# Decayed linear attention plus state-space mixing, then a 64-expert routed feed-forward

A Trainium2 kernel in raw Bass, and a series of changes to it. Each change is traced through the code, then its result is given.

The kernel runs three phases on hand-placed engine queues: `mixers` loops over `B` = 4 sequences, `experts` over 64 experts in pairs of slots, and `combine` over 16 token tiles. In `mixers` the tensor engine fills eight PSUM banks in the fixed order of `USES`, and `filled` and `drained` count each bank's uses. The base kernel adds `HEAD` = 1 to every `drained` counter and to `routed` and `spread` before the loop, and the matching waits add `HEAD` too. Data passes through four DRAM scratch tensors, `bc_dram` inside `mixers` and the other three between phases, with DMA semaphores counting 16 per transfer. `Chain` numbers an engine's own steps so that a later instruction can wait for its predecessors' results.

## The inputs

The reference program's inputs, by name, type and shape:

~~~text
x: float32 [4, 512, 512]
ctx_1024: float32 [4, 512, 256]
L0_attn_Wq: float32 [512, 512]
L0_attn_Wk: float32 [512, 512]
L0_attn_Wv: float32 [512, 512]
L0_attn_Wo: float32 [512, 512]
L0_attn_rms_w: float32 [512]
L0_xattn_in_proj_w: float32 [512, 256]
L0_xattn_conv_w: float32 [512, 1, 4]
L0_xattn_conv_b: float32 [512]
L0_xattn_x_proj_w: float32 [48, 512]
L0_xattn_dt_proj_w: float32 [512, 16]
L0_xattn_dt_proj_b: float32 [512]
L0_xattn_A_log: float32 [512, 16]
L0_xattn_D: float32 [512]
L0_ffn_router_weight: float32 [64, 512]
L0_ffn_gate_up_proj: float32 [64, 512, 384]
L0_ffn_down_proj: float32 [64, 192, 512]
~~~

## The kernel

This version passes the check below. Parts that the changes do not touch are left out, as marked.

~~~python
from contextlib import ExitStack
import numpy as np
import concourse.bass as bass
from concourse import mybir
F32 = mybir.dt.float32
I32 = mybir.dt.int32
ALU = mybir.AluOpType
ACT = mybir.ActivationFunctionType
AX = mybir.AxisListType
P = 128
B, T, D = 4, 512, 512
NT = T // P
KD = D // P
HEADS, HD = 16, 32
GROUPS = D // P
HPG = HEADS // GROUPS
ROT = HD // 4
CTX = 256
KC = CTX // P
INNER, STATE, RANK, TAPS = 512, 16, 16, 4
MI = INNER // P
NG = 4
EXPERTS, TOPK, CAP, HID = 64, 8, 256, 192
CJ = CAP // P
SLOTS = EXPERTS * CAP
NTOK = B * T
TILES = NTOK // P
EPS = 1e-5
C_ID = 0
C_TRI = C_ID + P
C_BD = C_TRI + P
C_ROTA = C_BD + P
C_ROTB = C_ROTA + NT * 2 * ROT
C_QD = C_ROTB + NT * 2 * ROT
C_KD = C_QD + HEADS
C_RC = C_KD + HEADS
C_SLOT = C_RC + GROUPS
C_TRASH = C_SLOT + EXPERTS
C_TOK = C_TRASH + NT * TOPK
C_END = C_TOK + NT
USES = {
# ... lines 42 to 45 left out
           + ([f"U{c}"] if c < NT - 1 else [])] + [f"aT{NT - 1}", "logits"],
    "S1": [n for c in range(NT) for n in [f"r1_{c}"] + ([f"wo{c - 1}"] if c else []) + [f"r3_{c}"]] + [f"wo{NT - 1}", "pos"],
}
for _m in range(MI):
    USES[f"Y{_m}"] = [f"in{_m}", f"dt{_m}", f"y{_m}"]
BANK_OF = {use: (bank, n) for bank, uses in USES.items() for n, use in enumerate(uses)}
HEAD = 1
VECTOR_STEPS, SCALAR_STEPS, POOL_STEPS = 68, 5, 9
def wait(eng, sem, value):
    if isinstance(value, int) and value <= 0:
        return
    eng.wait_ge(sem, value)
def pause(eng, spare):
    eng.tensor_tensor(spare[:, 0:1], spare[:, 1:2], spare[:, 1:2], ALU.mult)
class Chain:
    def __init__(self, eng, sem, base=0):
        self.eng, self.sem, self.base, self.n = eng, sem, base, 0
    def step(self, instruction):
        instruction.then_inc(self.sem, 1)
        self.n += 1
    def settle(self):
        self.eng.wait_ge(self.sem, self.base + self.n)
def build(nc, x, ctx, wq, wk, wv, wo, rms_w, in_w, conv_w, conv_b, xp_w, dt_w, dt_b, a_log, d_skip,
          router, gate_up, down, consts, dmask, out, scratch="Internal"):
    bc_dram = nc.dram_tensor("bc_rows", [B, 2 * STATE, T], F32, kind=scratch).ap()
    x2_dram = nc.dram_tensor("x2_rows", [NTOK, D], F32, kind=scratch).ap()
    table_dram = nc.dram_tensor("slot_table", [2 * SLOTS, 1], I32, kind=scratch).ap()
    ye_dram = nc.dram_tensor("expert_rows", [SLOTS, D], F32, kind=scratch).ap()
    with ExitStack() as whole:
        def keep(name, shape, dt=F32):
            return whole.enter_context(nc.sbuf_tensor(name, shape, dt))
        cs = keep("cs", [P, C_END])
        slot_idx = keep("slot_idx", [P, TILES, TOPK], I32)
        slot_w = keep("slot_w", [P, TILES, TOPK])
        half = keep("half", [P, NT])
        spare = [keep(f"spare{i}", [P, 3]) for i in range(2)]
        ident = cs[:, C_ID:C_ID + P]
        mixers(nc, x, ctx, wq, wk, wv, wo, rms_w, in_w, conv_w, conv_b, xp_w, dt_w, dt_b, a_log, d_skip,
               router, consts, dmask, bc_dram, x2_dram, table_dram, cs, ident, slot_idx, slot_w, half, spare)
        experts(nc, gate_up, down, x2_dram, table_dram, ye_dram, ident, spare)
        combine(nc, x2_dram, ye_dram, out, slot_idx, slot_w, half, spare)
def mixers(nc, x, ctx, wq, wk, wv, wo, rms_w, in_w, conv_w, conv_b, xp_w, dt_w, dt_b, a_log, d_skip,
           router, consts, dmask_in, bc_dram, x2_dram, table_dram, cs, ident, slot_idx, slot_w, half, spare):
    with ExitStack() as mem:
        def sb(name, shape, dt=F32):
            return mem.enter_context(nc.sbuf_tensor(name, shape, dt))
        def sem(name):
            return mem.enter_context(nc.semaphore(name))
        bank = {n: mem.enter_context(nc.psum_tensor(f"bank_{n}", [P, 512], F32)) for n in USES}
# ... lines 95 to 99 left out
        rT = sb("rT", [P, KD, EXPERTS])
        dmask = sb("dmask", [P, HPG, GROUPS * P])
        conv_c = sb("conv_c", [P, MI, TAPS])
        vecs = sb("vecs", [P, 4 * MI])
# ... lines 104 to 145 left out
        ctxT = h
        zero_i = kv[:, :, :].rearrange("p a b -> p (a b)")[:, 0:SLOTS // P].bitcast(I32)
        flat_pr = pr[:, :, :, :].rearrange("p a b c -> p (a b c)")
        lsm, prob, mask = (flat_pr[:, n * NT * EXPERTS:(n + 1) * NT * EXPERTS].rearrange("p (j e) -> p j e", j=NT)
                           for n in range(3))
        acc = dbu[:, 0, :, :]
        ex = dbu[:, 0, :, :]
        ln = dbu[:, 1, :, :]
        lin = h
# ... lines 155 to 159 left out
        tmp2 = rot[:, :, :, :, :].rearrange("p a h b c -> p (a h b c)")[:, D:2 * D]
        hot = h[:, :, :].rearrange("p a b -> p (a b)").rearrange("p (j k e) -> p (j k) e", j=NT, k=TOPK)
        setup(nc, wq, wk, wv, wo, rms_w, in_w, conv_w, conv_b, xp_w, dt_w, dt_b, a_log, d_skip, router,
              consts, dmask_in, table_dram, cs, ident, half, spare, wqkv, wo_sb, in_wT, xp_wT, dt_wT, rT, dmask,
              conv_c, vecs, rms_c, a_sc, ones, xin, da, bmat, cmat, x1, prev, tok_f, spill_f, zero_i, bank)
        filled = {n: sem(f"filled_{n}") for n in USES}
        drained = {n: sem(f"drained_{n}") for n in USES}
        ctx_loaded = sem("ctx_loaded")
        x_loaded = [sem(f"x_loaded{i}") for i in range(2)]
        bc_stored = sem("bc_stored")
        bc_loaded = [sem(f"bc_loaded{i}") for i in range(2)]
        x2_stored = sem("x2_stored")
        scattered = sem("scattered")
        spread = sem("spread")
        convolved = sem("convolved")
        u_ready = sem("u_ready")
        soft_ready = sem("soft_ready")
        dt_ready = sem("dt_ready")
        dtu_ready = sem("dtu_ready")
        da_ready = sem("da_ready")
        dbu_ready = sem("dbu_ready")
        scanned = sem("scanned")
        yc_ready = sem("yc_ready")
        y_summed = sem("y_summed")
        rotated = sem("rotated")
# ... lines 185 to 198 left out
        masked = sem("masked")
        routed = sem("routed")
        vector_steps = sem("vector_steps")
        scalar_steps = sem("scalar_steps")
        pool_steps = sem("pool_steps")
        def count(use, b):
            name, n = BANK_OF[use]
            return name, len(USES[name]) * b + n + 1
        def to_fill(eng, use, b):
            name, value = count(use, b)
            wait(eng, drained[name], HEAD + value - 1)
            return bank[name]
        def full(eng, use, b):
            name, value = count(use, b)
            wait(eng, filled[name], value)
            return bank[name]
        def taken(eng, use, b):
            name, value = count(use, b)
            wait(eng, drained[name], HEAD + value)
        def fill_sem(use):
            return filled[BANK_OF[use][0]]
        def drain_sem(use):
            return drained[BANK_OF[use][0]]
        def last_sequence_over(eng, b):
            wait(eng, routed, HEAD + b)
        SCANS = MI * (STATE // NG)
        def state_ready(eng, c, b):
            if c == 0:
                taken(eng, "U0", b)
            else:
                wait(eng, kv_ready, (NT - 2) * b + c)
        def states_summed(eng, n, b):
            g, m = divmod(n, MI)
            if g < STATE // NG - 1:
                wait(eng, y_summed, (SCANS - MI) * b + n + 1)
            else:
                full(eng, f"y{m}", b)
        block = mem.enter_context(nc.Block())
        @block.sync
        def _(sp):
            with sp.Fori(0, B) as b:
                last_sequence_over(sp, b)
                sp.dma_start(ctx_sb, ctx[b].rearrange("(t p) d -> p t d", p=P)).then_inc(ctx_loaded, 16)
                def load_x(c):
                    if c >= 2:
                        wait(sp, stats_ready, NT * b + c - 1)
                    sp.dma_start(x_in[:, c % 2, :], x[b, c * P:(c + 1) * P, :]).then_inc(x_loaded[c % 2], 16)
                load_x(0)
                load_x(1)
                taken(sp, "xdbl", b)
                sp.dma_start(bc_dram[b], xdbl[RANK:, :]).then_inc(bc_stored, 16)
                wait(sp, bc_stored, 16 * (b + 1))
                for g in range(STATE // NG):
                    if g >= 2:
                        wait(sp, yc_ready, SCANS * b + MI * (g - 1))
                    for dst, row in ((bmat, NG * g), (cmat, STATE + NG * g)):
                        sp.dma_start(dst[:, g % 2, :, :], bc_dram[b, row:row + NG, :].partition_broadcast(P))\
                            .then_inc(bc_loaded[g % 2], 16)
                    if 1 <= g < 3:
                        load_x(g + 1)
                for j in range(NT):
                    wait(sp, x2_ready, NT * b + j + 1)
                    sp.dma_start(x2_dram.rearrange("(b t p) d -> b t p d", b=B, p=P)[b, j], x2[:, j, :])\
                        .then_inc(x2_stored, 16)
            sp.wait_ge(x2_stored, 16 * NT * B)
            sp.wait_ge(bc_stored, 16 * B)
        @block.tensor
        def _(pe):
            with pe.Fori(0, B) as b:
# ... lines 268 to 289 left out
                for m in range(MI):
                    ps = to_fill(pe, f"dt{m}", b)
                    pe.matmul(ps[:, :], dt_wT[:, m * P:(m + 1) * P], xdbl[0:RANK, :], start=True, stop=True)\
                        .then_inc(fill_sem(f"dt{m}"), 1)
                def sum_states(g, m):
                    n = MI * g + m
                    if g == 0:
                        to_fill(pe, f"y{m}", b)
                    wait(pe, yc_ready, SCANS * b + n + 1)
                    for i in range(NG):
                        ins = pe.matmul(bank[f"Y{m}"][:, :], ident, dbu[:, n % 2, i, :],
# ... lines 301 to 409 left out
                for j in range(NT):
                    dst = ps[:, j * EXPERTS:(j + 1) * EXPERTS]
                    pe.matmul(dst, cs[:, C_TRI:C_TRI + P], mask[:, j, :], start=True, stop=False)
                    for i in range(j):
                        pe.matmul(dst, ones[:, :], mask[:, i, :], start=False, stop=False)
                    ins = pe.matmul(dst, ones[:, :], prev[:, :], start=False, stop=True)
                ins.then_inc(fill_sem("pos"), 1)
        @block.scalar
        def _(act):
            with act.Fori(0, B) as b:
                last_sequence_over(act, b)
                own = Chain(act, scalar_steps, SCALAR_STEPS * b)
                def take(use, dst):
                    act.activation(dst, full(act, use, b)[0:dst.shape[0], :], ACT.Copy).then_inc(drain_sem(use), 1)
                for k in range(KC):
                    take(f"ctx{k}", ctxT[:, k, :])
                for m in range(MI):
                    take(f"in{m}", xin[:, m, TAPS - 1:])
# ... lines 428 to 432 left out
                for m in range(MI):
                    ps = full(act, f"dt{m}", b)
                    own.step(act.activation(ex[:, m, :], ps[:, :], ACT.Abs, bias=dtb[:, m:m + 1]))
                    act.activation(lin[:, m, :], ps[:, :], ACT.Relu, bias=dtb[:, m:m + 1]).then_inc(drain_sem(f"dt{m}"), 1)
                own.settle()
                own.step(act.activation(ex, ex, ACT.Exp, scale=-1.0))
                own.settle()
                act.activation(ln, ex, ACT.Ln, bias=1.0).then_inc(soft_ready, 1)
                def decays(n):
                    g, m = divmod(n, MI)
                    if n == 0:
                        wait(act, dt_ready, b + 1)
                    if n >= 2:
                        wait(act, scanned, SCANS * b + n - 1)
                    for i in range(NG):
                        s = NG * g + i
                        ins = act.activation(da[:, n % 2, i, 1:], dt[:, m, 1:], ACT.Exp, scale=a_sc[:, m, s:s + 1])
                    ins.then_inc(da_ready, 1)
                def square(c):
                    taken(act, f"O{c}", b)
                    act.activation(junk[:, :], flat(attn[:, :, :]), ACT.Square, accum_out=ssq[:, c:c + 1]).then_inc(squared, 1)
# ... lines 454 to 472 left out
                for m in range(MI):
                    wait(act, x1_ready, NT * b + m + 1)
                    if m == 0:
                        wait(act, dbu_ready, SCANS * (b + 1))
                    act.activation(sz[:, m, :], x1[:, m, :], ACT.Silu).then_inc(sz_ready, 1)
                for j in range(NT):
                    take(f"x2T{j}", x2T[:, j, :])
                taken(act, "logits", b)
                act.activation(lsm[:, :, :], lsm[:, :, :], ACT.Exp).then_inc(exped, 1)
                wait(act, x2_stored, 16 * NT * (b + 1))
            assert own.n == SCALAR_STEPS, own.n
        @block.gpsimd
        def _(pool):
            with pool.Fori(0, B) as b:
                last_sequence_over(pool, b)
                own = Chain(pool, pool_steps, POOL_STEPS * b)
                def root(dst, src, scale, done):
                    pause(pool, spare[1])
                    own.step(pool.tensor_scalar(dst, src, scale, EPS, ALU.mult, ALU.add))
                    own.settle()
                    pool.tensor_tensor(dst, dst, half[:, 0:dst.shape[1]], ALU.pow).then_inc(done, 1)
                def inputs(n):
# ... lines 495 to 501 left out
                for m in range(MI):
                    pool.tensor_tensor(dtu[:, m, :], dt[:, m, :], u[:, m, :], ALU.mult).then_inc(dtu_ready, 1)
                wait(pool, dtu_ready, MI * (b + 1))
                for c in range(NT):
# ... lines 506 to 515 left out
                    if c < NT - 1:
# ... lines 517 to 519 left out
                        pool.tensor_tensor(kdec[:, :, :], qk[:, HEADS:, :],
                                           cs[:, C_KD:C_KD + HEADS].unsqueeze(2).broadcast_to([P, HEADS, HD]),
                                           ALU.mult).then_inc(kdec_ready, 1)
                    if 1 <= c < NT - 1:
                        state_ready(pool, c - 1, b)
                        pool.tensor_tensor(kvs[:, :, :], kv[:, :, :],
                                           cs[:, C_RC:C_RC + GROUPS].unsqueeze(2).broadcast_to([P, GROUPS, P]),
                                           ALU.mult).then_inc(kv_scaled, 1)
                wait(pool, stats_ready, NT * b + NT - 1)
                root(rstd[:, NT - 2:NT - 1], mv[:, NT - 2, 1:2], 1.0, rstd_ready)
                wait(pool, squared, NT * (b + 1))
                root(rms[:, NT - 1:NT], ssq[:, NT - 1:NT], 1.0 / D, rms_ready)
                wait(pool, stats_ready, NT * (b + 1))
                root(rstd[:, NT - 1:NT], mv[:, NT - 1, 1:2], 1.0, rstd_ready)
                wait(pool, stats2_ready, NT * (b + 1))
                wait(pool, x1_ready, NT * (b + 1))
                root(rstd[:, :], mv[:, :, 1], 1.0, rstd2_ready)
                wait(pool, routed, HEAD + b + 1)
                pause(pool, spare[1])
                for j in range(NT):
                    for k in range(TOPK):
                        n = j * TOPK + k
                        pool.indirect_dma_start(table_dram, bass.IndirectOffsetOnAxis(ap=idx_s[:, n:n + 1], axis=0),
                                                tok_i[:, j:j + 1], None).then_inc(scattered, 16)
                wait(pool, scattered, 16 * NT * TOPK * (b + 1))
                wait(pool, spread, HEAD + b)
                pool.tensor_tensor(spare[1][:, 2:3], spare[1][:, 1:2], spare[1][:, 1:2], ALU.mult).then_inc(spread, 1)
            pool.wait_ge(scattered, 16 * TILES * TOPK)
            assert own.n == POOL_STEPS, own.n
        @block.vector
        def _(dve):
            for s in (*drained.values(), routed, spread):
                dve.sem_inc(s, HEAD)
            with dve.Fori(0, B) as b:
                last_sequence_over(dve, b)
                wait(dve, spread, HEAD + b)
                own = Chain(dve, vector_steps, VECTOR_STEPS * b)
                for t in range(TAPS):
                    for m in range(MI):
                        src = xin[:, m, t:t + T]
                        if t == 0:
                            taken(dve, f"in{m}", b)
                            own.step(dve.tensor_scalar(acc[:, m, :], src, conv_c[:, m, 0:1], None, ALU.mult))
                            continue
                        ins = dve.scalar_tensor_tensor(out=acc[:, m, :], in0=src, scalar=conv_c[:, m, t:t + 1],
# ... lines 565 to 569 left out
                    if t < TAPS - 1:
                        own.settle()
                wait(dve, soft_ready, b + 1)
                own.step(dve.tensor_scalar(dt[:, :, :], ex, 1.0, None, ALU.add))
                own.settle()
                own.step(dve.scalar_tensor_tensor(out=dt[:, :, :], in0=dt[:, :, :], scalar=1.0, in1=ex,
                                                  op0=ALU.subtract, op1=ALU.subtract))
                own.settle()
                own.step(dve.tensor_tensor(dt[:, :, :], ln, dt[:, :, :], ALU.subtract))
                own.settle()
                own.step(dve.scalar_tensor_tensor(out=dt[:, :, :], in0=dt[:, :, :], scalar=0.0, in1=ex,
                                                  op0=ALU.max, op1=ALU.min))
                own.settle()
                dve.tensor_tensor(dt[:, :, :], lin[:, :, :], dt[:, :, :], ALU.add).then_inc(dt_ready, 1)
                wait(dve, dt_ready, b + 1)
                def scan(n):
                    g, m = divmod(n, MI)
                    if n:
                        wait(dve, yc_ready, SCANS * b + n)
                    wait(dve, da_ready, SCANS * b + n + 1)
                    wait(dve, dbu_ready, SCANS * b + n + 1)
                    dve.tensor_tensor_scan(h[:, :, :].rearrange("p s t -> p (s t)"),
                                           da[:, n % 2, :, :].rearrange("p s t -> p (s t)"),
                                           dbu[:, n % 2, :, :].rearrange("p s t -> p (s t)"),
                                           0.0, ALU.mult, ALU.add).then_inc(scanned, 1)
                    wait(dve, scanned, SCANS * b + n + 1)
                    if m == 0:
                        wait(dve, bc_loaded[g % 2], 64 * b + 32 * (g // 2 + 1))
                    dve.tensor_tensor(dbu[:, n % 2, :, :], h[:, :, :], cmat[:, g % 2, :, :], ALU.mult).then_inc(yc_ready, 1)
                def rotate(c):
                    taken(dve, f"q{c}", b)
# ... lines 601 to 605 left out
                    for n, (part, col) in enumerate(((0, C_ROTA), (HD // 2, C_ROTB))):
                        table = cs[:, col + c * 2 * ROT:col + (c + 1) * 2 * ROT].rearrange("p (a r) -> p a r", a=2)
                        own.step(dve.tensor_tensor(rot[:, n, :, :, :], qk[:, :, part:part + ROT].unsqueeze(2).broadcast_to(pair),
                                                   table.unsqueeze(1).broadcast_to(pair), ALU.mult))
                    own.settle()
                    own.step(dve.tensor_tensor(qk[:, :, 0:ROT], rot[:, 0, :, 0, :], rot[:, 1, :, 0, :], ALU.add))
                    dve.tensor_tensor(qk[:, :, HD // 2:HD // 2 + ROT], rot[:, 1, :, 1, :], rot[:, 0, :, 1, :], ALU.subtract)\
                        .then_inc(rotated, 1)
                def mask_scores(c, r):
                    use = f"r{r}_{c}"
                    dve.tensor_tensor(pr[:, r, :, :].rearrange("p g c -> p (g c)"), full(dve, use, b)[:, :], dmask[:, r, :],
                                      ALU.mult).then_inc(drain_sem(use), 1)
# ... lines 618 to 651 left out
                def normalise(dst, c, done):
                    dve.tensor_scalar(dst[:, c, :], dst[:, c, :], mv[:, c, 0:1], rstd[:, c:c + 1], ALU.subtract, ALU.mult)\
                        .then_inc(done, 1)
                def first_norm(c):
                    wait(dve, stats_ready, NT * b + c + 1)
                    wait(dve, rstd_ready, NT * b + c + 1)
                    normalise(x1, c, x1_ready)
# ... lines 659 to 699 left out
                def each(t):
                    return t.unsqueeze(2).broadcast_to([P, NT, EXPERTS])
# ... lines 702 to 721 left out
                own.settle()
                dve.tensor_scalar(mask[:, :, :], mask[:, :, :], 0.0, None, ALU.is_lt).then_inc(masked, 1)
                own.step(dve.reciprocal(small[:, 0, :], small[:, 3, :]))
                own.settle()
# ... lines 726 to 763 left out
                dve.scalar_tensor_tensor(out=idx_s[:, :].rearrange("p (j k) -> p j k", j=NT), in0=idxf[:, 0, :, :],
                                         scalar=-1.0, in1=idxf[:, 1, :, :], op0=ALU.add, op1=ALU.add).then_inc(routed, 1)
            assert own.n == VECTOR_STEPS, own.n
def flat(t):
    return t.rearrange("p a b -> p (a b)")
def setup(nc, wq, wk, wv, wo, rms_w, in_w, conv_w, conv_b, xp_w, dt_w, dt_b, a_log, d_skip, router,
          consts, dmask_in, table_dram, cs, ident, half, spare, wqkv, wo_sb, in_wT, xp_wT, dt_wT, rT, dmask,
          conv_c, vecs, rms_c, a_sc, ones, xin, da, stage1, stage2, x1, prev, tok_f, spill_f, zero_i, bank):
    with ExitStack() as mem:
        def sem(name):
            return mem.enter_context(nc.semaphore(name))
# ... lines 775 to 794 left out
        def _(sp):
            sp.dma_start(cs[:, :], consts).then_inc(const_loaded, 16)
            sp.dma_start(raw_in, in_w.rearrange("(t p) d -> p t d", p=P)).then_inc(raw_loaded, 16)
            sp.dma_start(raw_dt, dt_w.rearrange("(t p) r -> p t r", p=P)).then_inc(raw_loaded, 16)
            sp.dma_start(raw_xp, xp_w).then_inc(raw_loaded, 16)
            sp.dma_start(raw_r, router).then_inc(raw_loaded, 16)
            sp.dma_start(a_sc[:, :, :], a_log.rearrange("(m p) s -> p m s", p=P)).then_inc(raw_loaded, 16)
            sp.dma_start(wo_sb[:, :, :], wo.rearrange("(k p) n -> p k n", p=P)).then_inc(wo_loaded, 16)
            for n, w in enumerate((wq, wk, wv)):
                sp.dma_start(wqkv[:, n, :, :], w.rearrange("(k p) n -> p k n", p=P)).then_inc(weights_loaded, 16)
            sp.dma_start(dmask[:, :, :], dmask_in).then_inc(weights_loaded, 16)
            wait(sp, zeroed, 1)
            sp.dma_start(table_dram[0:SLOTS, :].rearrange("(p n) a -> p (n a)", p=P), zero_i).then_inc(table_cleared, 16)
            sp.wait_ge(weights_loaded, 80)
            sp.wait_ge(table_cleared, 16)
        @block.scalar
        def _(act):
            for n, vec in enumerate((conv_b, dt_b, d_skip, rms_w)):
                act.dma_start(raw_vec[n * MI:(n + 1) * MI, :], vec.rearrange("(k p) -> k p", p=P)).then_inc(raw_loaded, 16)
            act.dma_start(conv_c[:, :, :], conv_w.rearrange("(m p) a t -> p m (a t)", p=P)).then_inc(weights_loaded, 16)
            act.wait_ge(raw_loaded, 16 * 9)
            act.activation(a_sc[:, :, :], a_sc[:, :, :], ACT.Exp).then_inc(a_exp, 1)
            for k, name in enumerate(("A0", "A1")):
                act.wait_ge(turned, k + 1)
                act.activation(in_wT[:, k, :], bank[name][:, :], ACT.Copy).then_inc(copied, 1)
            act.wait_ge(turned, 3)
            act.activation(xp_wT[:, :, :], bank["S0"][:, 0:MI * (RANK + 2 * STATE)].rearrange("p (m r) -> p m r", m=MI),
                           ACT.Copy).then_inc(copied, 1)
            act.wait_ge(turned, 4)
            act.activation(dt_wT[:, :], bank["S1"][0:RANK, :], ACT.Copy).then_inc(copied, 1)
            act.wait_ge(turned, 5)
            act.activation(rT[:, :, :], bank["Y0"][:, 0:KD * EXPERTS].rearrange("p (k e) -> p k e", k=KD), ACT.Copy)\
                .then_inc(copied, 1)
            act.wait_ge(turned, 6)
            act.activation(vecs[:, :], bank["Y1"][:, 0:4 * MI], ACT.Copy).then_inc(copied, 1)
            act.wait_ge(weights_loaded, 80)
        @block.tensor
        def _(pe):
            pe.wait_ge(const_loaded, 16)
            pe.wait_ge(raw_loaded, 16 * 9)
            for k, name in enumerate(("A0", "A1")):
                for t in range(MI):
                    ins = pe.transpose(bank[name][:, t * P:(t + 1) * P], raw_in[:, t, k * P:(k + 1) * P], ident)
                ins.then_inc(turned, 1)
            rows = RANK + 2 * STATE
            for m in range(MI):
                ins = pe.transpose(bank["S0"][:, m * rows:(m + 1) * rows], raw_xp[:, m * P:(m + 1) * P],
                                   ident[0:rows, 0:rows])
            ins.then_inc(turned, 1)
            for m in range(MI):
                ins = pe.transpose(bank["S1"][0:RANK, m * P:(m + 1) * P], raw_dt[:, m, :], ident)
            ins.then_inc(turned, 1)
            for k in range(KD):
                ins = pe.transpose(bank["Y0"][:, k * EXPERTS:(k + 1) * EXPERTS], raw_r[:, k * P:(k + 1) * P],
                                   ident[0:EXPERTS, 0:EXPERTS])
            ins.then_inc(turned, 1)
            pe.transpose(bank["Y1"][:, 0:4 * MI], raw_vec, ident[0:4 * MI, 0:4 * MI]).then_inc(turned, 1)
        @block.vector
        def _(dve):
            dve.memset(zero_i, 0).then_inc(zeroed, 1)
            dve.memset(half[:, :], -0.5)
            for s in spare:
                dve.memset(s[:, :], 1.0)
            dve.memset(ones[:, :], 1.0)
            dve.memset(prev[:, :], 0.0)
            dve.memset(da[:, :, :, 0:1], 0.0)
            dve.memset(xin[:, :, 0:TAPS - 1], 0.0).then_inc(pads, 1)
            dve.wait_ge(const_loaded, 16)
            dve.tensor_copy(tok_f[:, :], cs[:, C_TOK:C_TOK + NT])
            dve.tensor_copy(spill_f[:, :], cs[:, C_TRASH:C_TRASH + NT * TOPK])
            dve.wait_ge(a_exp, 1)
            dve.tensor_scalar(a_sc[:, :, :], a_sc[:, :, :], -1.0, None, ALU.mult).then_inc(a_ready, 1)
            dve.wait_ge(wo_loaded, 16)
            dve.wait_ge(copied, 6)
            for k in range(KD):
                ins = dve.tensor_scalar(wo_sb[:, k, :], wo_sb[:, k, :], rms_c[:, k:k + 1], None, ALU.mult)
            ins.then_inc(a_ready, 1)
            dve.wait_ge(a_ready, 2)
def experts(nc, gate_up, down, x2_dram, table_dram, ye_dram, ident, spare):
    with ExitStack() as mem:
        def sb(name, shape, dt=F32):
            return mem.enter_context(nc.sbuf_tensor(name, shape, dt))
        def ps(name):
            return mem.enter_context(nc.psum_tensor(name, [P, 512], F32))
        def sem(name):
            return mem.enter_context(nc.semaphore(name))
# ... lines 881 to 916 left out
        def _(sp):
            sp.dma_start(tab_i[:, :], table_dram[0:SLOTS, :].rearrange("(n p) a -> n (p a)", p=P)).then_inc(table_loaded, 16)
            def load(e, slot):
                if not (isinstance(e, int) and e < 2):
                    wait(sp, high_done, e - 1)
                sp.dma_start(w1[:, slot, :, :], gate_up[e].rearrange("(k p) f -> p k f", p=P)).then_inc(w1_loaded[slot], 16)
                if not (isinstance(e, int) and e < 2):
                    wait(sp, out_done, CJ * (e - 1))
                sp.dma_start(w2[:, slot, 0, :], down[e, 0:P, :]).then_inc(w2_loaded[slot], 16)
                sp.dma_start(w2[P - H2:, slot, 1, :], down[e, P:, :]).then_inc(w2_loaded[slot], 16)
            load(0, 0)
            load(1, 1)
            def store(e, slot):
                for j in range(CJ):
                    wait(sp, ye_ready, CJ * e + j + 1)
                    sp.dma_start(ye_dram.rearrange("(e j p) d -> e j p d", e=EXPERTS, p=P)[e, j], ye[:, slot, j, :])\
                        .then_inc(ye_stored[slot], 16)
            with sp.Fori(0, (EXPERTS - 2) // 2) as i:
                for s in range(2):
                    load(2 * i + 2 + s, s)
                    store(2 * i + s, s)
            store(EXPERTS - 2, 0)
            store(EXPERTS - 1, 1)
            for s in range(2):
                sp.wait_ge(ye_stored[s], 16 * CJ * (EXPERTS // 2))
        @block.gpsimd
        def _(pool):
            def gather(e, slot, pair):
                if not (isinstance(e, int) and e < 2):
                    wait(pool, xe_turned, CJ * (e - 1))
                    wait(pool, gathered[slot], 16 * CJ * pair)
                pool.tensor_copy(idx[:, slot, :], tokens[:, e, :] if isinstance(e, int)
                                 else flat(tokens[:, bass.ds(e, 1), :])).then_inc(idx_ready, 1)
                wait(pool, idx_ready, e + 1)
                pause(pool, spare[1])
                for j in range(CJ):
                    pool.indirect_dma_start(xe[:, slot, j, :], None, x2_dram,
                                            bass.IndirectOffsetOnAxis(ap=idx[:, slot, j:j + 1], axis=0))\
                        .then_inc(gathered[slot], 16)
            wait(pool, tokens_ready, 1)
            gather(0, 0, 0)
            gather(1, 1, 0)
            with pool.Fori(0, (EXPERTS - 2) // 2) as i:
                for s in range(2):
                    gather(2 * i + 2 + s, s, i + 1)
# ... lines 962 to 994 left out
        def _(pe):
            pe.wait_ge(table_float, 1)
            pe.transpose(turn_ps[0][:, 0:P], tab_f[:, :], ident).then_inc(table_turned, 1)
            pe.wait_ge(tokens_ready, 1)
            turn(pe, 0, 0, 0)
            turn(pe, 1, 1, 0)
            first_product(pe, 0, 0, 0)
            turn(pe, 2, 0, 1)
            first_product(pe, 1, 1, 0)
            second_product(pe, 0, 0, 0)
            with pe.Fori(0, (EXPERTS - 4) // 2) as i:
                turn(pe, 2 * i + 3, 1, i + 1)
                first_product(pe, 2 * i + 2, 0, i + 1)
                second_product(pe, 2 * i + 1, 1, i)
                turn(pe, 2 * i + 4, 0, i + 2)
                first_product(pe, 2 * i + 3, 1, i + 1)
                second_product(pe, 2 * i + 2, 0, i + 1)
            last = EXPERTS // 2 - 1
            turn(pe, EXPERTS - 1, 1, last)
            first_product(pe, EXPERTS - 2, 0, last)
            second_product(pe, EXPERTS - 3, 1, last - 1)
            first_product(pe, EXPERTS - 1, 1, last)
            second_product(pe, EXPERTS - 2, 0, last)
            second_product(pe, EXPERTS - 1, 1, last)
        def take_turned(act, e, slot):
            for j in range(CJ):
                wait(act, xe_turned, CJ * e + j + 1)
                if not (isinstance(e, int) and e < 2):
                    wait(act, high_done, e - 1)
                act.activation(xeT[:, slot, :, j * P:(j + 1) * P], turn_ps[j][:, :].rearrange("p (k t) -> p k t", k=KD),
                               ACT.Copy).then_inc(xeT_ready, 1)
        def gates(act, e, slot):
            wait(act, low_done, e + 1)
            if not (isinstance(e, int) and e < 2):
                wait(act, hid_ready, 2 * (e - 1))
            act.activation(sg[:, slot, 0:CAP], low_ps[slot][:, 0:CAP], ACT.Silu).then_inc(silu_low, 1)
            wait(act, high_done, e + 1)
            act.activation(sg[P - H2:, slot, CAP:], high_ps[slot][0:H2, 0:CAP], ACT.Silu).then_inc(silu_high, 1)
        @block.scalar
        def _(act):
            take_turned(act, 0, 0)
            take_turned(act, 1, 1)
            gates(act, 0, 0)
            take_turned(act, 2, 0)
            gates(act, 1, 1)
            take_turned(act, 3, 1)
            gates(act, 2, 0)
            with act.Fori(1, (EXPERTS - 2) // 2) as i:
                take_turned(act, 2 * i + 2, 0)
                gates(act, 2 * i + 1, 1)
                take_turned(act, 2 * i + 3, 1)
                gates(act, 2 * i + 2, 0)
            gates(act, EXPERTS - 1, 1)
        def gated(dve, e, slot):
            if not (isinstance(e, int) and e < 2):
                wait(dve, out_done, CJ * (e - 1))
            wait(dve, silu_low, e + 1)
            dve.tensor_tensor(hid[:, slot, 0:CAP], low_ps[slot][:, CAP:], sg[:, slot, 0:CAP], ALU.mult).then_inc(hid_ready, 1)
            wait(dve, silu_high, e + 1)
            dve.tensor_tensor(hid[P - H2:, slot, CAP:], high_ps[slot][H2:, 0:CAP], sg[P - H2:, slot, CAP:], ALU.mult)\
                .then_inc(hid_ready, 1)
        def take_out(dve, e, slot, pair):
            if not (isinstance(e, int) and e < 2):
                wait(dve, ye_stored[slot], 16 * CJ * pair)
            for j in range(CJ):
                wait(dve, out_done, CJ * e + j + 1)
                dve.tensor_copy(ye[:, slot, j, :], out_ps[j][:, :]).then_inc(ye_ready, 1)
        @block.vector
        def _(dve):
            dve.wait_ge(table_loaded, 16)
            dve.tensor_copy(tab_f[:, :], tab_i[:, :]).then_inc(table_float, 1)
            dve.wait_ge(table_turned, 1)
            dve.tensor_copy(tokens[:, :, :].rearrange("p e j -> p (e j)"), turn_ps[0][:, 0:P]).then_inc(tokens_ready, 1)
            gated(dve, 0, 0)
            gated(dve, 1, 1)
            take_out(dve, 0, 0, 0)
            gated(dve, 2, 0)
            take_out(dve, 1, 1, 0)
            with dve.Fori(1, (EXPERTS - 2) // 2) as i:
                gated(dve, 2 * i + 1, 1)
                take_out(dve, 2 * i, 0, i)
                gated(dve, 2 * i + 2, 0)
                take_out(dve, 2 * i + 1, 1, i)
            gated(dve, EXPERTS - 1, 1)
            take_out(dve, EXPERTS - 2, 0, EXPERTS // 2 - 1)
            take_out(dve, EXPERTS - 1, 1, EXPERTS // 2 - 1)
def combine(nc, x2_dram, ye_dram, out, slot_idx, slot_w, half, spare):
    with ExitStack() as mem:
        def sb(name, shape, dt=F32):
            return mem.enter_context(nc.sbuf_tensor(name, shape, dt))
        def sem(name):
            return mem.enter_context(nc.semaphore(name))
        rows = sb("rows", [P, 2, TOPK, D])
        xr = sb("xr", [P, 2, D])
        even = sb("even", [P, 2, D])
# ... lines 1090 to 1102 left out
        PER = TOPK + 1
        block = mem.enter_context(nc.Block())
        @block.sync
        def _(sp):
            for t in range(TILES):
                s = t % 2
                if t >= 2:
                    sp.wait_ge(summed, t - 1)
                sp.dma_start(xr[:, s, :], x2_dram[t * P:(t + 1) * P, :]).then_inc(xr_loaded[s], 16)
                if t:
                    sp.wait_ge(final, t)
                    sp.dma_start(out.rearrange("b (t p) d -> (b t) p d", p=P)[t - 1], even[:, 1 - s, :])\
                        .then_inc(out_stored[1 - s], 16)
            sp.wait_ge(final, TILES)
            sp.dma_start(out.rearrange("b (t p) d -> (b t) p d", p=P)[TILES - 1], even[:, 1, :]).then_inc(out_stored[1], 16)
            for s in range(2):
                sp.wait_ge(out_stored[s], 16 * (TILES // 2))
        @block.gpsimd
        def _(pool):
            def root_of(t):
                s = t % 2
                pool.wait_ge(var_ready, t + 1)
                pool.tensor_scalar(root[:, s:s + 1], mvc[:, s, 1:2], 1.0, EPS, ALU.mult, ALU.add).then_inc(shifted, 1)
                pool.wait_ge(shifted, t + 1)
                pool.tensor_tensor(root[:, s:s + 1], root[:, s:s + 1], half[:, 0:1], ALU.pow).then_inc(root_ready, 1)
            for t in range(TILES):
                if t >= 2:
                    pool.wait_ge(summed, t - 1)
                for k in range(TOPK):
                    pool.indirect_dma_start(rows[:, t % 2, k, :], None, ye_dram,
                                            bass.IndirectOffsetOnAxis(ap=slot_idx[:, t, k:k + 1], axis=0))\
                        .then_inc(rows_gathered[t % 2], 16)
                if t >= 2:
                    root_of(t - 2)
            root_of(TILES - 2)
            root_of(TILES - 1)
        @block.vector
        def _(dve):
# ... lines 1141 to 1145 left out
            for t in range(TILES):
                s = t % 2
                own = Chain(dve, sum_steps, PER * t)
                dve.wait_ge(xr_loaded[s], 16 * (t // 2 + 1))
                dve.wait_ge(rows_gathered[s], 16 * TOPK * (t // 2 + 1))
                if t >= 2:
                    dve.wait_ge(out_stored[s], 16 * (t // 2))
# ... lines 1153 to 1166 left out
                own.step(dve.bn_stats(stt[:, s, :], even[:, s, :]))
                own.settle()
                dve.bn_aggr(mvc[:, s, :], stt[:, s, :]).then_inc(var_ready, 1)
                if t:
                    last_norm(t - 1)
            last_norm(TILES - 1)
def constants():
    c = np.zeros((P, C_END), np.float32)
    p = np.arange(P)
    c[:, C_ID:C_ID + P] = np.eye(P)
    c[:, C_TRI:C_TRI + P] = p[:, None] < p[None, :]
    c[:, C_BD:C_BD + P] = p[:, None] // HD == p[None, :] // HD
    freq = np.float32(1 / 1024) ** np.linspace(0, 1, ROT, dtype=np.float32)
    t = np.arange(T, dtype=np.float32)
    theta = (t[:, None] * freq[None, :]).astype(np.float64).reshape(NT, P, ROT)
    cos, sin = np.cos(theta), np.sin(theta)
    for col, pair in ((C_ROTA, (cos, sin)), (C_ROTB, (sin, cos))):
        c[:, col:col + NT * 2 * ROT] = np.stack(pair, 2).transpose(1, 0, 2, 3).reshape(P, -1)
    start = 2.0 ** (-2.0 ** (-(np.log2(HEADS) - 3)))
    slopes = np.array([start * start ** i for i in range(HEADS)], np.float32)
    r = np.exp(-slopes).astype(np.float32).astype(np.float64)
    c[:, C_QD:C_QD + HEADS] = r[None, :] ** (p[:, None] + 1.0)
    c[:, C_KD:C_KD + HEADS] = r[None, :] ** (P - 1.0 - p[:, None])
    for g in range(GROUPS):
        c[:, C_RC + g] = r[g * HPG + p // HD] ** float(P)
    c[:, C_SLOT:C_SLOT + EXPERTS] = np.arange(EXPERTS) * CAP + 1
    c[:, C_TRASH:C_TRASH + NT * TOPK] = SLOTS + 1 + p[:, None] + P * np.arange(NT * TOPK)[None, :]
    c[:, C_TOK:C_TOK + NT] = p[:, None] + P * np.arange(NT)[None, :]
    diff = p[None, :] - p[:, None]
    dm = np.where(diff >= 0, r[:, None, None] ** np.maximum(diff, 0)[None], 0.0)
    dm = dm.reshape(GROUPS, HPG, P, P).transpose(2, 1, 0, 3).reshape(P, HPG, GROUPS * P)
    return c, dm.astype(np.float32)
_INS = ["x", "ctx_1024", "L0_attn_Wq", "L0_attn_Wk", "L0_attn_Wv", "L0_attn_Wo", "L0_attn_rms_w", "L0_xattn_in_proj_w",
        "L0_xattn_conv_w", "L0_xattn_conv_b", "L0_xattn_x_proj_w", "L0_xattn_dt_proj_w", "L0_xattn_dt_proj_b",
        "L0_xattn_A_log", "L0_xattn_D", "L0_ffn_router_weight", "L0_ffn_gate_up_proj", "L0_ffn_down_proj"]
def kernel(**inputs):
    import concourse.bacc as bacc
    from concourse.bass_utils import run_bass_kernel_spmd
    nc = bacc.Bacc("TRN2", target_bir_lowering=False, num_devices=1)
    arrays, args = {}, []
    table, decay = constants()
    for name, a in [(n, inputs[n]) for n in _INS] + [("table", table), ("decay", decay)]:
        a = np.ascontiguousarray(a)
        arrays[f"in_{name}"] = a
        args.append(nc.dram_tensor(f"in_{name}", a.shape, F32, kind="ExternalInput").ap())
    args.append(nc.dram_tensor("out", (B, T, D), F32, kind="ExternalOutput").ap())
# ... lines 1213 to 1215 left out
~~~

## The check

Each version is built for the chip and then run in the instruction-level simulator with its race detector on. The run must end, and the outputs must be finite and agree with the reference within bounds. A version can fail by a data race (a PSUM bank conflict among them), a semaphore race, a deadlock, NaN or inf, wrong values, a read of memory that it has not written, or a refusal by the build. The simulator fills memory that was never written with NaN and refuses most reads of bytes that still belong to an earlier tile.

## Change 1, to the kernel above

~~~diff
--- before.py
+++ after.py
@@ -49,7 +49,6 @@
 for _m in range(MI):
     USES[f"Y{_m}"] = [f"in{_m}", f"dt{_m}", f"y{_m}"]
 BANK_OF = {use: (bank, n) for bank, uses in USES.items() for n, use in enumerate(uses)}
-HEAD = 1
 VECTOR_STEPS, SCALAR_STEPS, POOL_STEPS = 68, 5, 9
 def wait(eng, sem, value):
     if isinstance(value, int) and value <= 0:
@@ -78,7 +77,7 @@
         slot_idx = keep("slot_idx", [P, TILES, TOPK], I32)
         slot_w = keep("slot_w", [P, TILES, TOPK])
         half = keep("half", [P, NT])
-        spare = [keep(f"spare{i}", [P, 3]) for i in range(2)]
+        spare = [keep(f"spare{i}", [P, 2]) for i in range(2)]
         ident = cs[:, C_ID:C_ID + P]
         mixers(nc, x, ctx, wq, wk, wv, wo, rms_w, in_w, conv_w, conv_b, xp_w, dt_w, dt_b, a_log, d_skip,
                router, consts, dmask, bc_dram, x2_dram, table_dram, cs, ident, slot_idx, slot_w, half, spare)
@@ -170,7 +169,6 @@
         bc_loaded = [sem(f"bc_loaded{i}") for i in range(2)]
         x2_stored = sem("x2_stored")
         scattered = sem("scattered")
-        spread = sem("spread")
         convolved = sem("convolved")
         u_ready = sem("u_ready")
         soft_ready = sem("soft_ready")
@@ -206,7 +204,7 @@
             return name, len(USES[name]) * b + n + 1
         def to_fill(eng, use, b):
             name, value = count(use, b)
-            wait(eng, drained[name], HEAD + value - 1)
+            wait(eng, drained[name], value - 1)
             return bank[name]
         def full(eng, use, b):
             name, value = count(use, b)
@@ -214,13 +212,13 @@
             return bank[name]
         def taken(eng, use, b):
             name, value = count(use, b)
-            wait(eng, drained[name], HEAD + value)
+            wait(eng, drained[name], value)
         def fill_sem(use):
             return filled[BANK_OF[use][0]]
         def drain_sem(use):
             return drained[BANK_OF[use][0]]
         def last_sequence_over(eng, b):
-            wait(eng, routed, HEAD + b)
+            wait(eng, routed, b)
         SCANS = MI * (STATE // NG)
         def state_ready(eng, c, b):
             if c == 0:
@@ -418,6 +416,7 @@
         def _(act):
             with act.Fori(0, B) as b:
                 last_sequence_over(act, b)
+                wait(act, x2_stored, 16 * NT * b)
                 own = Chain(act, scalar_steps, SCALAR_STEPS * b)
                 def take(use, dst):
                     act.activation(dst, full(act, use, b)[0:dst.shape[0], :], ACT.Copy).then_inc(drain_sem(use), 1)
@@ -479,7 +478,6 @@
                     take(f"x2T{j}", x2T[:, j, :])
                 taken(act, "logits", b)
                 act.activation(lsm[:, :, :], lsm[:, :, :], ACT.Exp).then_inc(exped, 1)
-                wait(act, x2_stored, 16 * NT * (b + 1))
             assert own.n == SCALAR_STEPS, own.n
         @block.gpsimd
         def _(pool):
@@ -534,25 +532,20 @@
                 wait(pool, stats2_ready, NT * (b + 1))
                 wait(pool, x1_ready, NT * (b + 1))
                 root(rstd[:, :], mv[:, :, 1], 1.0, rstd2_ready)
-                wait(pool, routed, HEAD + b + 1)
+                wait(pool, routed, b + 1)
                 pause(pool, spare[1])
                 for j in range(NT):
                     for k in range(TOPK):
                         n = j * TOPK + k
                         pool.indirect_dma_start(table_dram, bass.IndirectOffsetOnAxis(ap=idx_s[:, n:n + 1], axis=0),
                                                 tok_i[:, j:j + 1], None).then_inc(scattered, 16)
-                wait(pool, scattered, 16 * NT * TOPK * (b + 1))
-                wait(pool, spread, HEAD + b)
-                pool.tensor_tensor(spare[1][:, 2:3], spare[1][:, 1:2], spare[1][:, 1:2], ALU.mult).then_inc(spread, 1)
             pool.wait_ge(scattered, 16 * TILES * TOPK)
             assert own.n == POOL_STEPS, own.n
         @block.vector
         def _(dve):
-            for s in (*drained.values(), routed, spread):
-                dve.sem_inc(s, HEAD)
             with dve.Fori(0, B) as b:
                 last_sequence_over(dve, b)
-                wait(dve, spread, HEAD + b)
+                wait(dve, scattered, 16 * NT * TOPK * b)
                 own = Chain(dve, vector_steps, VECTOR_STEPS * b)
                 for t in range(TAPS):
                     for m in range(MI):
@@ -584,8 +577,7 @@
                 wait(dve, dt_ready, b + 1)
                 def scan(n):
                     g, m = divmod(n, MI)
-                    if n:
-                        wait(dve, yc_ready, SCANS * b + n)
+                    wait(dve, yc_ready, SCANS * b + n)
                     wait(dve, da_ready, SCANS * b + n + 1)
                     wait(dve, dbu_ready, SCANS * b + n + 1)
                     dve.tensor_tensor_scan(h[:, :, :].rearrange("p s t -> p (s t)"),
@@ -1035,11 +1027,7 @@
             take_turned(act, 0, 0)
             take_turned(act, 1, 1)
             gates(act, 0, 0)
-            take_turned(act, 2, 0)
-            gates(act, 1, 1)
-            take_turned(act, 3, 1)
-            gates(act, 2, 0)
-            with act.Fori(1, (EXPERTS - 2) // 2) as i:
+            with act.Fori(0, (EXPERTS - 2) // 2) as i:
                 take_turned(act, 2 * i + 2, 0)
                 gates(act, 2 * i + 1, 1)
                 take_turned(act, 2 * i + 3, 1)
@@ -1066,11 +1054,7 @@
             dve.wait_ge(table_turned, 1)
             dve.tensor_copy(tokens[:, :, :].rearrange("p e j -> p (e j)"), turn_ps[0][:, 0:P]).then_inc(tokens_ready, 1)
             gated(dve, 0, 0)
-            gated(dve, 1, 1)
-            take_out(dve, 0, 0, 0)
-            gated(dve, 2, 0)
-            take_out(dve, 1, 1, 0)
-            with dve.Fori(1, (EXPERTS - 2) // 2) as i:
+            with dve.Fori(0, (EXPERTS - 2) // 2) as i:
                 gated(dve, 2 * i + 1, 1)
                 take_out(dve, 2 * i, 0, i)
                 gated(dve, 2 * i + 2, 0)
~~~

The change removes `HEAD` and `spread`, so counters start at zero, moves the `x2_stored` and `scattered` waits to sequence starts, narrows `spare`, and rolls peeled expert steps back into loops. Two things are to be checked: whether every wait whose loop-computed value is zero on the first pass is legal and sufficient, and whether `idx_s` is rewritten only after the previous sequence's scatters have read it.

`wait` drops only Python integers, so a value computed from `b` reaches `wait_ge` even when it is 0. All counters now start at 0 and count real events only. The first use of a bank asks `to_fill` for `value - 1` = 0, `last_sequence_over` asks `routed` for 0, and `scan(0)` asks `yc_ready` for 0. In sequence 0 no earlier event of these counters has to be awaited, and a counter at 0 meets each. In the rolled expert loops the zeros at `i` = 0 are `hid_ready` and `out_done` for expert 1 and `ye_stored` for experts 0 and 1, each the first user of its slot. Expert 2 still waits for `high_done` 1 and `hid_ready` 2, and 31 trips cover the same experts.

The vector engine writes `idx_s` as its last instruction of a sequence. The pool's 32 scatters read it and add 16 × 32 = 512 to `scattered`. `wait(dve, scattered, 16 * NT * TOPK * b)` at the next head asks for all 512b, so every earlier scatter has finished. The scalar engine's wait for `x2_stored` at 64b is the one that stood at the end of its previous pass. `pause` touches columns 0 and 1 only, which a two-column `spare` holds.

Verdict: it passes the check.

Result: the version passed the check.

## Change 2, to the kernel above

~~~diff
--- before.py
+++ after.py
@@ -78,7 +78,7 @@
         slot_idx = keep("slot_idx", [P, TILES, TOPK], I32)
         slot_w = keep("slot_w", [P, TILES, TOPK])
         half = keep("half", [P, NT])
-        spare = [keep(f"spare{i}", [P, 3]) for i in range(2)]
+        spare = [keep(f"spare{i}", [P, 2]) for i in range(2)]
         ident = cs[:, C_ID:C_ID + P]
         mixers(nc, x, ctx, wq, wk, wv, wo, rms_w, in_w, conv_w, conv_b, xp_w, dt_w, dt_b, a_log, d_skip,
                router, consts, dmask, bc_dram, x2_dram, table_dram, cs, ident, slot_idx, slot_w, half, spare)
@@ -542,8 +542,7 @@
                         pool.indirect_dma_start(table_dram, bass.IndirectOffsetOnAxis(ap=idx_s[:, n:n + 1], axis=0),
                                                 tok_i[:, j:j + 1], None).then_inc(scattered, 16)
                 wait(pool, scattered, 16 * NT * TOPK * (b + 1))
-                wait(pool, spread, HEAD + b)
-                pool.tensor_tensor(spare[1][:, 2:3], spare[1][:, 1:2], spare[1][:, 1:2], ALU.mult).then_inc(spread, 1)
+                pool.tensor_tensor(spare[1][:, 0:1], spare[1][:, 1:2], spare[1][:, 1:2], ALU.mult).then_inc(spread, 1)
             pool.wait_ge(scattered, 16 * TILES * TOPK)
             assert own.n == POOL_STEPS, own.n
         @block.vector
~~~

The change narrows `spare` to two columns, drops the pool's wait on `spread`, and sends the closing multiply to `spare[1][:, 0:1]`, the column that `pause` writes. Two things are to be checked: whether each pool increment of `spread` is ordered after the vector engine's `HEAD` increment and the pool's earlier ones, and whether the pool's writes to `spare[1][:, 0:1]` need no further ordering.

The vector engine adds `HEAD` to `spread` before its loop. The pool's increment in sequence b follows `wait(pool, routed, HEAD + b + 1)`, which the vector engine's last instruction of sequence b satisfies. At the head of that sequence the vector engine passed `wait(dve, spread, HEAD + b)`, so the `HEAD` increment and all b earlier pool increments were already in. The increments stay ordered without the dropped wait.

`pause(pool, spare[1])` writes `spare[1][:, 0:1]` and carries no `then_inc`. Inside `root` a counted step and `own.settle()` follow it on the same engine. The `pause` after the `routed` wait has no such successor: next come 32 scatters, then `wait(pool, scattered, 16 * NT * TOPK * (b + 1))`, which only DMA completions raise. The closing multiply then writes the same column. No semaphore reports that the earlier write ended, so the race detector sees two unordered writes to one address.

The Trainium skill's "GPSIMD Engine Reference" gives each core the same 16 partitions in every instruction, taken in turn, and both writes store 1.0. A chip would not be harmed; the check's ordering rule is broken.

Verdict: it fails with a data race.

Result: the version failed with a data race.

~~~text
RaceCondition: Single-core race (core 0)
WRITE(spare1) without proper synchronization with prior op WRITE(spare1) which is Pool instruction #58, but this WRITE is only synchronized with Pool instructions through #57.
Prior Instruction I-1636 :  PL TensorTensor wait:S[routed]>=R[Pool_tmp_1633] out=[dt.float32@spare1_set:[[2, 128], [1, 1]]] in=[dt.float32@spare1_set+1:[[2, 128], [1, 1]], dt.float32@spare1_set+1:[[2, 128], [1, 1]]] op=AluOpType.mult 
Current Instruction I-1736 :  PL TensorTensor wait:S[scattered]>=R[Pool_tmp_1733] out=[dt.float32@spare1_set:[[2, 128], [1, 1]]] in=[dt.float32@spare1_set+1:[[2, 128], [1, 1]], dt.float32@spare1_set+1:[[2, 128], [1, 1]]] op=AluOpType.mult  update:S[spread]++1
~~~

## Change 3, on top of change 1

~~~diff
--- before.py
+++ after.py
@@ -65,7 +65,7 @@
     def settle(self):
         self.eng.wait_ge(self.sem, self.base + self.n)
 def build(nc, x, ctx, wq, wk, wv, wo, rms_w, in_w, conv_w, conv_b, xp_w, dt_w, dt_b, a_log, d_skip,
-          router, gate_up, down, consts, dmask, out, scratch="Internal"):
+          router, gate_up, down, consts, dmask, out, scratch="ExternalOutput"):
     bc_dram = nc.dram_tensor("bc_rows", [B, 2 * STATE, T], F32, kind=scratch).ap()
     x2_dram = nc.dram_tensor("x2_rows", [NTOK, D], F32, kind=scratch).ap()
     table_dram = nc.dram_tensor("slot_table", [2 * SLOTS, 1], I32, kind=scratch).ap()
@@ -1027,7 +1027,11 @@
             take_turned(act, 0, 0)
             take_turned(act, 1, 1)
             gates(act, 0, 0)
-            with act.Fori(0, (EXPERTS - 2) // 2) as i:
+            take_turned(act, 2, 0)
+            gates(act, 1, 1)
+            take_turned(act, 3, 1)
+            gates(act, 2, 0)
+            with act.Fori(1, (EXPERTS - 2) // 2) as i:
                 take_turned(act, 2 * i + 2, 0)
                 gates(act, 2 * i + 1, 1)
                 take_turned(act, 2 * i + 3, 1)
@@ -1054,7 +1058,11 @@
             dve.wait_ge(table_turned, 1)
             dve.tensor_copy(tokens[:, :, :].rearrange("p e j -> p (e j)"), turn_ps[0][:, 0:P]).then_inc(tokens_ready, 1)
             gated(dve, 0, 0)
-            with dve.Fori(0, (EXPERTS - 2) // 2) as i:
+            gated(dve, 1, 1)
+            take_out(dve, 0, 0, 0)
+            gated(dve, 2, 0)
+            take_out(dve, 1, 1, 0)
+            with dve.Fori(1, (EXPERTS - 2) // 2) as i:
                 gated(dve, 2 * i + 1, 1)
                 take_out(dve, 2 * i, 0, i)
                 gated(dve, 2 * i + 2, 0)
~~~

The change unrolls the first expert-loop iteration on the scalar and vector engines, starts those loops at one, and makes the scratch tensors external outputs. Two things are to be checked: whether the peeled `take_turned`, `gates`, `gated` and `take_out` calls keep each expert's order, slot and wait values, and whether the scratch tensors can be external outputs while the kernel also reads them.

`act.Fori(0, 31)` at `i` = 0 ran `take_turned` for expert 2 in slot 0, `gates` for 1 in slot 1, `take_turned` for 3 in slot 1 and `gates` for 2 in slot 0. The peeled calls name the same experts, slots and order, and the loop covers `i` = 1 to 30. As Python integers, experts below 2 skip `hid_ready`, `out_done` and `ye_stored`, whose values there were 0. Experts 2 and 3 still wait for `high_done` 1 and 2, `gates(act, 2, 0)` for `hid_ready` 2, and `gated(dve, 2, 0)` for `out_done` 2. At `i` = 1, `take_out` for expert 2 asks `ye_stored[0]` for 32, which is expert 0's two stores. The tails for experts 62 and 63 are untouched.

The scratch kind alters no name, shape or access pattern, and `out` is its own tensor. The reads inside the kernel stay behind completions: `bc_stored` at 16(b + 1), `x2_stored` at 256, `scattered` at 2048 and each `ye_stored` at 1024. In the printed lines only the cleared `SLOTS` rows of `table_dram` are read back, so an external kind exposes no unwritten byte to the kernel.

Verdict: it passes the check.

Result: the version passed the check.

## Change 4, to the kernel above

~~~diff
--- before.py
+++ after.py
@@ -479,7 +479,6 @@
                     take(f"x2T{j}", x2T[:, j, :])
                 taken(act, "logits", b)
                 act.activation(lsm[:, :, :], lsm[:, :, :], ACT.Exp).then_inc(exped, 1)
-                wait(act, x2_stored, 16 * NT * (b + 1))
             assert own.n == SCALAR_STEPS, own.n
         @block.gpsimd
         def _(pool):
@@ -534,7 +533,7 @@
                 wait(pool, stats2_ready, NT * (b + 1))
                 wait(pool, x1_ready, NT * (b + 1))
                 root(rstd[:, :], mv[:, :, 1], 1.0, rstd2_ready)
-                wait(pool, routed, HEAD + b + 1)
+                wait(pool, routed, b + 1)
                 pause(pool, spare[1])
                 for j in range(NT):
                     for k in range(TOPK):
~~~

The change removes the scalar engine's wait on `x2_stored` at the end of each sequence and makes the pool wait for `b + 1` on `routed` before its scatters. Two things are to be checked: whether that wait on `routed` holds the scatters until the current sequence's `idx_s` is written, and whether the bytes of `x2` are overwritten only after their stores to `x2_dram` have read them.

`routed` is among the counters to which the vector engine adds `HEAD` before its loop, so it stands at 1 while sequence 0 is still running. The only printed instruction that raises it afterwards is the last of a sequence, the `scalar_tensor_tensor` with `out=idx_s[:, :]`, which takes it to 2. `wait(pool, routed, b + 1)` asks for 1 in sequence 0, and the head increment alone meets it.

The pool's preceding waits, `stats2_ready` and `x1_ready` at `NT`, concern earlier stages and say nothing of `idx_s`. After `root(rstd[:, :], mv[:, :, 1], 1.0, rstd2_ready)` and one `pause`, the first `indirect_dma_start` takes its offsets from `idx_s[:, n:n + 1]`. No line places the vector's write before it, and in sequence 0 no earlier sequence has left values there. The scatter reads offsets from memory never written.

For `x2`, SP's four stores per sequence add 64 to `x2_stored`. The diff removes the one printed wait on that counter inside the loop; the remaining one, `sp.wait_ge(x2_stored, 16 * NT * B)`, comes after it. The bytes of `x2` are next overwritten only when sequence 1 runs, after the scatters of sequence 0 have already failed.

Verdict: it reads memory that it has not written, or goes out of bounds.

Result: the version read memory that it had not written, or went out of bounds.

~~~text
RuntimeError: Attempt to read data for sbuf tensor idx_s (id: 57) accessed memory that's uninitialized
~~~
